# A change to a kernel

A Trainium2 kernel in raw Bass. Each change is traced through the code before it is run; then its result is given, and at the end why.

## The inputs

The reference program's inputs, by name, type and shape:

~~~text
x: float32 [64, 64, 256]
ctx_2048: float32 [64, 64, 256]
L0_ffn_w_r: float32 [256]
L0_ffn_b_r: float32 []
L0_ffn_w1: float32 [256, 1024]
L0_ffn_b1: float32 [1024]
L0_ffn_w2: float32 [1024, 256]
L0_ffn_b2: float32 [256]
L1_xattn_Wi: float32 [768, 16]
L1_xattn_bi: float32 [16]
L1_xattn_Wf: float32 [768, 16]
L1_xattn_bf: float32 [16]
L1_xattn_ln_scale: float32 [256]
L1_ffn_w1: float32 [1024, 256]
L1_ffn_b1: float32 [1024]
L1_ffn_ln_g: float32 [1024]
L1_ffn_ln_b: float32 [1024]
L1_ffn_w2: float32 [256, 1024]
L1_ffn_b2: float32 [256]
L2_xattn_Wq: float32 [256, 256]
L2_xattn_bq: float32 [256]
L2_xattn_Wk: float32 [256, 256]
L2_xattn_bk: float32 [256]
L2_xattn_Wv: float32 [256, 256]
L2_xattn_bv: float32 [256]
L2_xattn_Wo: float32 [256, 256]
L2_xattn_bo: float32 [256]
L2_ffn_w_gate: float32 [1024, 256]
L2_ffn_w_up: float32 [1024, 256]
L2_ffn_w_down: float32 [256, 1024]
L3_xattn_decay: float32 []
L3_xattn_W_in: float32 [256, 256]
L3_xattn_b_in: float32 [256]
L3_xattn_W_out: float32 [256, 256]
L3_xattn_b_out: float32 [256]
L3_xattn_gamma: float32 [256]
L3_xattn_beta: float32 [256]
L3_ffn_kernel: float32 [256, 256]
L3_ffn_bias: float32 [256]
~~~

## The kernel

This version passes the check below. Parts that the changes do not touch are left out, as marked.

~~~python
from contextlib import ExitStack
import numpy as np
import concourse.bass as bass
from concourse import mybir
ALU = mybir.AluOpType
ACT = mybir.ActivationFunctionType
AX = mybir.AxisListType
F32 = mybir.dt.float32
BF16 = mybir.dt.bfloat16
P = 128
B, L, D = 64, 64, 256
N = B * L
T = N // P
G = 4
NG = T // G
KC = D // P
FF = 4 * D
# ... lines 18 to 22 left out
MAGIC = 12582912.0
BIG = 1.0e30
class Scope:
    def __init__(self, nc, ctx, name):
        self.nc, self.ctx, self.name, self.sems = nc, ctx, name, []
        ctx.callback(self.close)
    def sb(self, name, shape, dt=F32):
        return self.ctx.enter_context(self.nc.sbuf_tensor(f"{self.name}_{name}", shape, dt))
    def ps(self, name, shape, dt=F32):
        return self.ctx.enter_context(self.nc.psum_tensor(f"{self.name}_{name}", shape, dt))
    def sem(self, name):
        self.sems.append(self.nc.alloc_semaphore(name=f"{self.name}_{name}"))
        return self.sems[-1]
# ... lines 36 to 39 left out
class Steps:
    def __init__(self, engine, done, per, i=0):
        self.engine, self.done, self.per, self.i, self.n = engine, done, per, i, 0
    def __call__(self, instruction):
        self.n += 1
        instruction.then_inc(self.done, 1)
        self.engine.wait_ge(self.done, self.i * self.per + self.n)
    def end(self):
        assert self.n == self.per, (self.n, self.per)
def held(engine, value):
    return value if isinstance(value, int) else engine.snap(value)
def spread(ap, dim, n):
    return ap.unsqueeze(dim).to_broadcast(list(ap.shape[:dim]) + [n] + list(ap.shape[dim:]))
def prepare(nc, io, X, CT, ident, zq, ck):
    with ExitStack() as ctx:
        s = Scope(nc, ctx, "prep")
        C = s.sb("C", [P, 2, G, D])
        Z = s.sb("Z", [P, G, D])
# ... lines 58 to 69 left out
        x_in, c_in = s.sem("x_in"), s.sem("c_in")
        stats_done, rstd_done, pool_step = s.sem("stats_done"), s.sem("rstd_done"), s.sem("pool_step")
        z_done = s.sem("z_done")
        z_part, z_rest, c_part, c_rest = s.sem("z_part"), s.sem("z_rest"), s.sem("c_part"), s.sem("c_rest")
        turned, ct_done = s.sem("turned"), s.sem("ct_done")
# ... lines 75 to 193 left out
def row_attention(nc, io, X, CT, identb, zq, ck, o_dram):
# ... lines 195 to 199 left out
    SCALE = float(DH0) ** -0.5
# ... lines 201 to 220 left out
        scores, maxed, pool_step, split, turned, row_out = (
            s.sem(x) for x in ("scores", "maxed", "pool_step", "split", "turned", "row_out"))
        row_in = [s.sem(f"row_in{b}") for b in range(2)]
        o_back = [s.sem(f"o_back{b}") for b in range(2)]
        shifted, exped, v_in, pv, o_out = (s.sem(x) for x in ("shifted", "exped", "v_in", "pv", "o_out"))
        to_dram, recip, scaled, added = (s.sem(x) for x in ("to_dram", "recip", "scaled", "added"))
# ... lines 227 to 305 left out
                def back(t, par):
                    sp.wait_ge(to_dram, t * 64 + 64)
                    if not isinstance(t, int) or t > 1:
                        sp.wait_ge(added, t * 16 - 16)
                    o = o_dram.rearrange("t q g c m -> (t q g) c m")[bass.ds(t * H2, H2)]
                    sp.dma_start(num[:, par], o[:, 0:DH0, :]).then_inc(o_back[par], 16)
                    sp.dma_start(den[:, par], spread(o[:, DH0, :], 1, DH0)).then_inc(o_back[par], 16)
# ... lines 313 to 483 left out
                def step(i, k, has_s=True, has_t=True):
                    t = i * 4 + k
                    past = not isinstance(i, int) or i > 0
                    if has_s:
                        for hh in range(H2):
                            max_of(t + 1, hh)
                    if past or k > 0:
                        invert(t - 1, (k + 1) % 2, i * 2 + (k - 1) // 2)
# ... lines 492 to 512 left out
def rounds(engine, step, last):
    step(0, 0)
    step(1, 1)
    with engine.Fori(1, NG // 2 - 1) as h:
        step(h * 2, 0)
        step(h * 2 + 1, 1)
    for g in range(NG - 2, last + 1):
        step(g, g % 2)
def is_group(g):
    return not isinstance(g, int) or 0 <= g < NG
# ... lines 523 to 525 left out
    def __init__(self, nc, s, X, eps=LN_EPS):
        self.nc, self.X, self.eps_value = nc, X, eps
# ... lines 528 to 533 left out
        self.set = s.sem("norm_set")
        self.stats_done, self.veps_done = s.sem("stats_done"), s.sem("veps_done")
        self.rstd_done, self.normed = s.sem("rstd_done"), s.sem("normed")
    def constants(self, pool):
        self.nc.gpsimd.memset(self.mhalf[:], -0.5).then_inc(self.set, 1)
        self.nc.gpsimd.memset(self.eps[:], self.eps_value).then_inc(self.set, 1)
        pool.wait_ge(self.set, 2)
    def on_pool(self, pool, g):
        pool.wait_ge(self.stats_done, g * G + G)
        self.nc.gpsimd.tensor_tensor(self.veps[:], self.mv[:, :, 1], self.eps[:], ALU.add).then_inc(self.veps_done, 1)
        pool.wait_ge(self.veps_done, g + 1)
        self.nc.gpsimd.tensor_tensor(self.rstd[:], self.veps[:], self.mhalf[:], ALU.pow).then_inc(self.rstd_done, 1)
    def on_vector(self, dve, g, Z):
        self.take_stats(dve, g)
        self.normalise(dve, g, Z)
# ... lines 549 to 560 left out
def selected_ffn(nc, io, X, ident):
    FC = FF // P
    SL = 2 * KEEP
    with ExitStack() as ctx:
        s = Scope(nc, ctx, "sffn")
        norm = Norm(nc, s, X)
        W1 = s.sb("W1", [P, KC, FF])
        W2 = s.sb("W2", [P, FC, D])
        b1 = s.sb("b1", [P, FC])
        b2 = s.sb("b2", [P, D])
        wr = s.sb("wr", [P, D])
        br = s.sb("br", [P, 1])
        Z = s.sb("Z", [P, 2, G, D])
        zw = s.sb("zw", [P, D])
        sc = s.sb("sc", [P, 2, G])
        same = s.sb("same", [P, P])
        own = s.sb("own", [P, L])
        before = s.sb("before", [P, L])
# ... lines 579 to 594 left out
        w_in, ready = s.sem("w_in"), s.sem("ready")
        steps, diag_done, rows_done, pick_done = (s.sem(x) for x in ("steps", "diag_done", "rows_done", "pick_done"))
        gathered, turned, xs_done, pt_done = (s.sem(x) for x in ("gathered", "turned", "xs_done", "pt_done"))
        hidden, gelued, put, os_done, scattered, x_done = (
            s.sem(x) for x in ("hidden", "gelued", "put", "os_done", "scattered", "x_done"))
        PER = 12
        with nc.Block() as block:
            @block.sync
            def _(sp):
                sp.dma_start(W1[:], io["L0_ffn_w1"].rearrange("(k p) f -> p k f", p=P)).then_inc(w_in, 16)
                sp.dma_start(W2[:], io["L0_ffn_w2"].rearrange("(k p) d -> p k d", p=P)).then_inc(w_in, 16)
                with nc.allow_non_contiguous_dma(reason="one column of biases for each chunk"):
                    sp.dma_start(b1[:], io["L0_ffn_b1"].rearrange("(k p) -> p k", p=P)).then_inc(w_in, 16)
                sp.dma_start(b2[:], spread(io["L0_ffn_b2"], 0, P)).then_inc(w_in, 16)
                sp.dma_start(wr[:], spread(io["L0_ffn_w_r"], 0, P)).then_inc(w_in, 16)
                sp.dma_start(br[:], spread(io["L0_ffn_b_r"], 0, P)).then_inc(w_in, 16)
                sp.wait_ge(w_in, 96)
# ... lines 612 to 635 left out
            def _(dve):
# ... lines 637 to 663 left out
                def back(g, w):
                    dve.wait_ge(put, g + 1)
                    dve.wait_ge(w_in, 96)
                    dve.wait_ge(scattered, g)
                    nc.vector.tensor_tensor(OS[:], psO[:], spread(b2[:], 1, 2), ALU.add).then_inc(os_done, 1)
                    dve.wait_ge(scattered, g + 1)
                    nc.vector.tensor_tensor(X[:, bass.ds(g * G, G), :], X[:, bass.ds(g * G, G), :], psX[:],
                                            ALU.add).then_inc(x_done, 1)
                pipeline(dve, front, back)
            @block.tensor
            def _(pe):
                def front(g, w):
# ... lines 676 to 682 stand in the diff
                        for j in range(G):
# ... lines 684 to 693 left out
                    for f in range(FC // 2):
                        if later(g, 1) or f > 1:
                            pe.wait_ge(gelued, g * FC + 2 * f - 2)
                        for ff in range(2):
                            c = 2 * f + ff
                            for k in range(KC):
# ... lines 700 to 705 stand in the diff
                        for c in range(FC):
                            mm = nc.tensor.matmul(psO[:, b, :], H[:, c, b * P:(b + 1) * P], W2[:, c, :],
# ... lines 708 to 711 left out
                    pe.wait_ge(x_done, g)
# ... lines 713 to 720 stand in the diff
                    act.wait_ge(gathered, g + 1)
                    nc.scalar.copy(XS[:], psG[:]).then_inc(xs_done, 1)
                    act.wait_ge(turned, g + 1)
# ... lines 724 to 726 left out
                    for c in range(FC):
# ... lines 728 to 730 left out
                        nc.scalar.activation(H[:, c, :], psH[:, (c // 2) % 2, c % 2, :], ACT.Gelu_apprx_tanh,
                                             bias=b1[:, c:c + 1]).then_inc(gelued, 1)
# ... lines 733 to 735 left out
HC = NH // KC
NP = NH // 2
# ... lines 738 to 756 stand in the diff
                for m in range(M):
                    for k in range(KC):
                        for c in range(KC):
                            mm = nc.tensor.transpose(psT[:, m, k, c * P:(c + 1) * P], W[:, m, c, k * P:(k + 1) * P],
                                                     ident[:])
                    mm.then_inc(turned, 1)
            @block.scalar
            def _(act):
                for m, (dram, WT) in enumerate(matrices):
# ... lines 766 to 775 stand in the diff
        self.psS = s.ps("psS", [P, KC, HC * L])
        self.psP = s.ps("psP", [P, 2, NP // 2, P])
        self.psO = s.ps("psO", [P, 512])
        self.set = s.sem("h_set")
# ... lines 780 to 792 stand in the diff
            if free[half] is not None:
# ... lines 794 to 829 left out
    def values(self, pe, g, w, j):
# ... lines 831 to 833 left out
        for i in range(NP):
            for b in range(2):
                mm = self.nc.tensor.matmul(self.psO[b * L:(b + 1) * L, i * 2 * VW:(i + 1) * 2 * VW],
                                           self.PT[:, j % 2, i, b * L:(b + 1) * L],
                                           self.VB[:, w, 2 * j + b, i].rearrange("p h d -> p (h d)"), start=True,
                                           stop=True, skip_group_check=True)
# ... lines 840 to 851 stand in the diff
        lscale = s.sb("lscale", [P, D])
        same, tri = s.sb("same", [P, P]), s.sb("tri", [P, P])
        own = s.sb("own", [P, L])
        mask = s.sb("mask", [P, HC, L], BF16)
        one = s.sb("one", [P, 1])
        Z = s.sb("Z", [P, G, D])
# ... lines 858 to 869 left out
        tw = s.sb("tw", [P, 13, G, NH])
# ... lines 871 to 881 stand in the diff
        with nc.Block() as block:
            @block.sync
            def _(sp):
# ... lines 885 to 891 left out
                sp.dma_start(gbias[:, NH:NG2], spread(io["L1_xattn_bf"], 0, P)).then_inc(w_in, 16)
# ... lines 893 to 898 stand in the diff
                    free = heads.free_after(sp, g)
                    sp.wait_ge(v_copied, vc)
                    for hp in range(2):
                        sp.dma_start(V2[hp * L:(hp + 1) * L], c_dram[:, bass.ds(b0, BG), :]).then_inc(v_in, 16)
# ... lines 903 to 905 left out
                    heads.expand(sp, g, lambda rows, c, half: CT[rows, c, bass.ds(starts[half], HG)], free)
                rounds(sp, lambda g, w: front(g, w) if is_group(g) else None, NG)
# ... lines 908 to 914 stand in the diff
# ... lines 915 to 958 left out
                rounds(pool, step, NG + 1)
# ... lines 960 to 965 stand in the diff
                dve.wait_ge(ready, READY)
                def front(g, w, i):
# ... lines 968 to 1113 left out
            def _(act):
# ... lines 1115 to 1144 left out
                def step(g, w):
                    bg, bw = g - 1, 1 - w
                    for i in range(G + 2):
# ... lines 1148 to 1159 left out
                        if is_group(g - 2) and i == TAIL_AT[0]:
# ... lines 1161 to 1163 left out
                            sc.activation(sq[:], cen[:], ACT.Square).then_inc(sq_done, 1)
                        if i == 2:
                            logarithms(g)
# ... lines 1167 to 1194 stand in the diff
            @block.vector
# ... lines 1196 to 1208 stand in the diff
                    step(nc.vector.tensor_scalar(W[:, m], W[:, m], inv[:, m:m + 1], MAGIC, ALU.mult, ALU.add))
                    step(nc.vector.tensor_scalar(W[:, m], W[:, m], MAGIC, 1.0, ALU.subtract, ALU.min))
                    nc.vector.tensor_scalar(R[:, m], W[:, m], -1.0, None, ALU.max).then_inc(ternary_done, 1)
                step.end()
            @block.tensor
            def _(pe):
# ... lines 1215 to 1219 left out
                for m, (dram, WT, scale) in enumerate(matrices):
# ... lines 1221 to 1223 left out
                    for half in range(2):
                        if m > 0:
                            pe.wait_ge(taken, 2 * m - 1 + half)
                        for n, (k, c) in enumerate(blocks[half * NB:half * NB + NB]):
                            mm = nc.tensor.transpose(psT[:, half, n, :], R[:, m, c * I + k * P:c * I + (k + 1) * P],
                                                     identb[:])
# ... lines 1230 to 1235 stand in the diff
                        act.wait_ge(turned, 2 * m + half + 1)
                        nc.scalar.copy(flat[:, half * NB * P:(half + 1) * NB * P],
                                       psT[:, half].rearrange("p n q -> p (n q)")).then_inc(taken, 1)
class Rounded:
    def __init__(self, nc, s, X, ident, rms_eps, floor):
        self.nc, self.ident, self.rms_eps, self.floor = nc, ident, rms_eps, floor
        self.norm = Norm(nc, s, X)
# ... lines 1243 to 1247 left out
        self.unit = s.sb("unit", [P, 2, G])
# ... lines 1249 to 1255 left out
        self.steps, self.rounded, self.turned, self.qt_done = (
            s.sem(x) for x in ("q_steps", "rounded", "q_turned", "qt_done"))
        self.set, self.rms_steps, self.r_done = s.sem("q_set"), s.sem("rms_steps"), s.sem("r_done")
        self.PER = 5 if rms_eps else 3
    def constants(self, pool):
        self.nc.gpsimd.memset(self.neg[:], -MAGIC).then_inc(self.set, 1)
        self.nc.gpsimd.memset(self.rms_e[:], self.rms_eps or 0.0).then_inc(self.set, 1)
        pool.wait_ge(self.set, 2)
        self.norm.constants(pool)
# ... lines 1265 to 1301 left out
    def on_tensor(self, pe, g):
        pe.wait_ge(self.rounded, g * G + G)
        pe.wait_ge(self.qt_done, g * KC)
        for k in range(KC):
            for j in range(G):
                mm = self.nc.tensor.transpose(self.psT[:, k, j * P:(j + 1) * P], self.ZM[:, j, k * P:(k + 1) * P],
                                              self.ident[:])
            mm.then_inc(self.turned, 1)
# ... lines 1310 to 1316 left out
        self.nc, self.X, self.identb, self.W2, self.w2_unit, self.eps = nc, X, identb, W2, w2_unit, eps
# ... lines 1318 to 1324 left out
        self.unit = s.sb("d_unit", [P, G])
# ... lines 1326 to 1328 left out
        self.magic = s.sb("magic", [P, 1])
# ... lines 1330 to 1334 left out
        self.set = s.sem("d_set")
# ... lines 1336 to 1339 left out
    def constants(self, pool):
        self.nc.gpsimd.memset(self.magic[:], MAGIC).then_inc(self.set, 1)
        self.nc.gpsimd.memset(self.mhalf[:], -0.5).then_inc(self.set, 1)
        pool.wait_ge(self.set, 2)
# ... lines 1344 to 1358 left out
        step = Steps(dve, self.steps, 6, g)
# ... lines 1360 to 1411 left out
def normed_ffn(nc, io, X, ident, identb):
    with ExitStack() as ctx:
        s = Scope(nc, ctx, "nffn")
# ... lines 1415 to 1422 stand in the diff
        uw = s.sb("uw", [P, G])
        stats = s.sb("stats2", [P, G, 2, 6])
        mv = s.sb("mv2", [P, G, 2])
# ... lines 1426 to 1445 stand in the diff
                        pool.wait_ge(agg, b * G + G)
                        nc.gpsimd.tensor_tensor(veps[:], mv[:, :, 1], q.norm.eps[:], ALU.add).then_inc(veps_done, 1)
                        pool.wait_ge(veps_done, b + 1)
# ... lines 1449 to 1455 left out
                    if is_group(b):
                        pool.wait_ge(down.x_done, b * G + G)
                        xs = X[:, bass.ds(b * G, G), :]
                        nc.gpsimd.tensor_tensor(xs, xs, spread(b2[:], 1, G), ALU.add).then_inc(b2_added, 1)
                q.on_pool(pool, 0)
                rounds(pool, step, NG)
# ... lines 1462 to 1468 stand in the diff
                    b, bw = g - 1, 1 - w
# ... lines 1470 to 1533 left out
            def _(act):
                def step(g, w):
# ... lines 1536 to 1551 left out
                    if is_group(g):
                        for j in range(G):
# ... lines 1554 to 1570 stand in the diff
        CG = s.sb("CG", [P, KC, G * P])
        mx = s.sb("mx", [P, 2, NH])
        rs = s.sb("rs", [P, 2, NH])
        AO = s.sb("AO", [P, 2, NH, DH])
# ... lines 1575 to 1594 stand in the diff
                    sp.wait_ge(v_used, vs)
                    sp.dma_start(CG[:], CT[:, :, bass.ds(at, G * P)]).then_inc(c_in, 16)
                    sp.wait_ge(taken, ks)
                    heads.expand(sp, g, lambda rows, c, half: KT[rows, c, half * HG:(half + 1) * HG], free)
# ... lines 1599 to 1607 stand in the diff
                    nc.gpsimd.tensor_tensor(xs, xs, spread(bo[:], 1, G), ALU.add).then_inc(bo_added, 1)
                def step(g, w):
                    if is_group(g + 1):
                        norm.on_pool(pool, g + 1)
                    if is_group(g - 1):
                        back(g - 1, 1 - w)
                norm.on_pool(pool, 0)
                rounds(pool, step, NG)
# ... lines 1616 to 1623 stand in the diff
                        dve.wait_ge(heads.valued, g * G - G)
# ... lines 1625 to 1629 left out
                def step(g, w):
                    bg = g - 1
                    for i in range(G + 2):
# ... lines 1633 to 1662 left out
                        if is_group(g + 1) and i == 3:
                            dve.wait_ge(used, g * 6 + 2)
                            norm.normalise(dve, g + 1, Z)
                norm.on_vector(dve, 0, Z)
# ... lines 1667 to 1673 stand in the diff
                        pe.wait_ge(v_taken, g * 2 * BG)
# ... lines 1675 to 1736 left out
                            project_out(bg, i - 2)
# ... lines 1738 to 1744 stand in the diff
                    for i in range(G + 2):
# ... lines 1746 to 1759 left out
                        if is_group(g) and i == 1:
                            if later(g, 2):
                                act.wait_ge(heads.scored, g * G - G)
                            for e in range(KC):
                                act.wait_ge(used, g * 6 + 3 + e)
                                nc.scalar.activation(heads.QT[:, w, e, :], psG[:, e, :], ACT.Identity,
                                                     bias=bq[:, e:e + 1]).then_inc(taken, 1)
                        if is_group(g) and i == 2:
                            for half in range(2):
                                act.wait_ge(heads.kx_in[half], g * 256)
                            for e in range(KC):
                                act.wait_ge(used, g * 6 + 5 + e)
                                nc.scalar.activation(KT[:, e, :], psG[:, e, :], ACT.Identity,
                                                     bias=bk[:, e:e + 1]).then_inc(taken, 1)
# ... lines 1774 to 1778 left out
def gated_ffn(nc, io, X, ident, identb):
    with ExitStack() as ctx:
# ... lines 1781 to 1783 left out
        W2 = s.sb("W2", [P, FF // P, D], BF16)
        ug, uu, u2 = s.sb("ug", [P, 1]), s.sb("uu", [P, 1]), s.sb("u2", [P, 1])
# ... lines 1786 to 1788 left out
        S = s.sb("S", [P, 2, HALF])
# ... lines 1790 to 1794 left out
        uw_done, up, gated, taken = (s.sem(x) for x in ("uw_done", "up", "gated", "taken"))
        with nc.Block() as block:
# ... lines 1797 to 1800 left out
                def step(g, w):
                    if is_group(g - 1):
                        down.power(pool, g - 1)
                    if is_group(g + 1):
                        q.on_pool(pool, g + 1)
# ... lines 1806 to 1867 left out
            def _(act):
                def step(g, w):
# ... lines 1870 to 1872 left out
                    for j in range(G):
# ... lines 1874 to 1876 left out
                        if is_group(g):
                            for h in range(2):
# ... lines 1879 to 1881 left out
                                nc.scalar.activation(S[:, h, :], psG[:, h, :], ACT.Silu,
                                                     scale=uwg[:, w, j:j + 1]).then_inc(gated, 1)
# ... lines 1884 to 1889 left out
def quantized_ffn(nc, io, X, ident, out):
    with ExitStack() as ctx:
# ... lines 1892 to 1894 left out
        W = s.sb("W", [P, KC, D], BF16)
        cols = s.sb("cols", [P, KC, 4])
        unit_w = s.sb("unit_w", [P, D])
        bias = s.sb("bias", [P, D])
        bq = s.sb("bq", [P, D])
# ... lines 1900 to 1902 left out
        Y = s.sb("Y", [P, 2, G, D])
# ... lines 1904 to 1916 stand in the diff
            @block.sync
            def _(sp):
                sp.dma_start(K[:], io["L3_ffn_kernel"].rearrange("(k p) f -> p k f", p=P)).then_inc(w_in, 16)
                sp.dma_start(bias[:], spread(io["L3_ffn_bias"], 0, P)).then_inc(w_in, 16)
                sp.wait_ge(w_in, 32)
                o = out.rearrange("(t u) l d -> (u l) t d", u=2)
                with sp.Fori(0, NG) as g:
                    sp.wait_ge(x_done, g + 1)
                    sp.dma_start(o[:, bass.ds(g * G, G), :], X[:, bass.ds(g * G, G), :]).then_inc(stored, 16)
                sp.wait_ge(stored, 16 * NG)
            @block.gpsimd
# ... lines 1928 to 1934 stand in the diff
                step = Steps(dve, k_steps, SETUP)
                dve.wait_ge(w_in, 32)
                dve.wait_ge(turned, 2)
# ... lines 1938 to 1951 left out
                dve.wait_ge(back_turned, 1)
                step(v.tensor_copy(W[:, 0, :], psW[:]))
# ... lines 1954 to 1984 stand in the diff
# ... lines 1985 to 1993 left out
                for k in range(KC):
                    if k == 1:
                        pe.wait_ge(k_steps, SETUP - 1)
                    for f in range(KC):
# ... lines 1998 to 2004 stand in the diff
                        if later(g, 1) or j > 1:
                            pe.wait_ge(scaled, t - 1)
                        for k in range(KC):
# ... lines 2008 to 2021 stand in the diff
        norm = Norm(nc, s, X)
        WI, WO = s.sb("WI", [P, KC, D]), s.sb("WO", [P, KC, D])
        WIT, WOT = s.sb("WIT", [P, KC, D]), s.sb("WOT", [P, KC, D])
        bi = s.sb("bi", [P, KC])
        bo = s.sb("bo", [L, D])
        gam, bet = s.sb("gam", [P, D]), s.sb("bet", [P, D])
# ... lines 2028 to 2038 left out
        Y = s.sb("Y", [P, 2, G, D])
# ... lines 2040 to 2078 left out
                def front(g, w):
                    norm.on_pool(pool, g)
                    pool.wait_ge(norm.normed, g * G + G)
                    if not later(g, 1):
                        pool.wait_ge(sum_in, 32)
                    nc.gpsimd.tensor_tensor(Y[:, w], Y[:, w], SM[:, bass.ds(g * G, G), :], ALU.add).then_inc(added, 1)
                def back(g, w):
                    pool.wait_ge(stats_done, g * G + G)
                    nc.gpsimd.tensor_tensor(veps[:], mv[:, :, 1], norm.eps[:], ALU.add).then_inc(veps_done, 1)
                    pool.wait_ge(veps_done, g + 1)
                    nc.gpsimd.tensor_tensor(rstd[:], veps[:], norm.mhalf[:], ALU.pow).then_inc(rstd_done, 1)
                    pool.wait_ge(normed, g * G + G)
                    nc.gpsimd.tensor_tensor(Y[:, w], Y[:, w], spread(gam[:], 1, G), ALU.mult).then_inc(gained, 1)
# ... lines 2092 to 2165 left out
            def _(act):
                act.wait_ge(w_in, 112)
                nc.scalar.activation(k[:, 0:1], decay[:], ACT.Exp, scale=-1.0).then_inc(expd, 1)
                for m, WT in enumerate((WIT, WOT)):
                    act.wait_ge(w_turned, m + 1)
                    nc.scalar.copy(WT[:], psW[:, m]).then_inc(w_copied, 1)
def mk_xattn_ffn_d4(nc, io, out):
# ... lines 2173 to 2176 left out
    with ExitStack() as ctx:
        s = Scope(nc, ctx, "all")
        X = s.sb("X", [P, T, D])
        CT = s.sb("CT", [P, KC, N])
        ident = s.sb("ident", [P, P])
        identb = s.sb("identb", [P, P], BF16)
        prepare(nc, io, X, CT, ident, zq, ck)
        with nc.Block() as block:
            @block.vector
            def _(dve):
# ... lines 2187 to 2195 stand in the diff
_INS = ["x", "ctx_2048", "L0_ffn_w_r", "L0_ffn_b_r", "L0_ffn_w1", "L0_ffn_b1", "L0_ffn_w2", "L0_ffn_b2",
# ... lines 2197 to 2201 left out
def kernel(**inputs):
# ... lines 2203 to 2207 left out
    arrays, io = {}, {}
    for name in _INS:
# ... lines 2210 to 2213 left out
        io[name] = nc.dram_tensor(f"in_{name}_dram", a.shape, _mybir.dt.from_np(a.dtype), kind="ExternalInput").ap()
# ... lines 2215 to 2218 left out
~~~

## The check

Each version is built for the chip and then run in the instruction-level simulator with its race detector on. The run must end, and the outputs must be finite and agree with the reference within bounds. A version can fail by a data race, a semaphore race, a deadlock, NaN or inf, wrong values, a read of memory that it has not written, or a refusal by the build. The simulator fills memory that was never written with NaN and refuses most reads of bytes that still belong to an earlier tile.

## Change 1, to the kernel above

~~~diff
--- before.py
+++ after.py
@@ -676,7 +676,7 @@
                     pe.wait_ge(diag_done, g + 1)
                     pe.wait_ge(pick_done, g)
                     nc.tensor.matmul(psR[:, :, 0:L], same[:], diag[:], start=True, stop=True).then_inc(rows_done, 1)
-                def back(g, w):
+                def gather_and_widen(g, w):
                     pe.wait_ge(pick_done, g + 1)
                     pe.wait_ge(xs_done, g)
                     for k in range(KC):
@@ -700,6 +700,7 @@
                                 mm = nc.tensor.matmul(psH[:, f % 2, ff, :], W1[:, k, c * P:(c + 1) * P], XS[:, k, :],
                                                       start=(k == 0), stop=(k == KC - 1))
                         mm.then_inc(hidden, 1)
+                def narrow_and_scatter(g):
                     pe.wait_ge(gelued, g * FC + FC)
                     pe.wait_ge(os_done, g)
                     for b in range(2):
@@ -713,8 +714,15 @@
                     for j in range(G):
                         mm = nc.tensor.matmul(psX[:, j, :], PT[:, j, :], OS[:, j // 2, :], start=True, stop=True)
                     mm.then_inc(scattered, 1)
+                def step(g, w):
+                    if is_group(g - 1):
+                        gather_and_widen(g - 1, 1 - w)
+                    if is_group(g):
+                        front(g, w)
+                    if is_group(g - 1):
+                        narrow_and_scatter(g - 1)
                 pe.wait_ge(ready, 14)
-                pipeline(pe, front, back)
+                rounds(pe, step, NG)
             @block.scalar
             def _(act):
                 def back(g, w):
@@ -738,19 +746,24 @@
 VW = DH + 1
 BG = 2 * G
 HG = G * P // 2
-def turn_weights(nc, name, ident, matrices):
+def turn_weights(nc, name, ident, matrices, loads=()):
     with ExitStack() as ctx:
         s = Scope(nc, ctx, name)
         M = len(matrices)
         W = s.sb("W", [P, M, KC, D])
         psT = s.ps("psT", [P, M, KC, D])
-        w_in, turned, taken = (s.sem(x) for x in ("w_in", "turned", "taken"))
+        w_in, turned, taken, side_in = (s.sem(x) for x in ("w_in", "turned", "taken", "side_in"))
         with nc.Block() as block:
             @block.sync
             def _(sp):
                 for m, (dram, WT) in enumerate(matrices):
                     sp.dma_start(W[:, m], dram.rearrange("(k p) d -> p k d", p=P)).then_inc(w_in, 16)
                 sp.wait_ge(w_in, 16 * M)
+                with nc.allow_non_contiguous_dma(reason="one column of biases for each chunk"):
+                    for tile, source in loads:
+                        sp.dma_start(tile[:], source).then_inc(side_in, 16)
+                if loads:
+                    sp.wait_ge(side_in, 16 * len(loads))
             @block.tensor
             def _(pe):
                 pe.wait_ge(w_in, 16 * M)
@@ -766,10 +779,8 @@
                     act.wait_ge(turned, m + 1)
                     nc.scalar.copy(WT[:], psT[:, m]).then_inc(taken, 1)
 class Heads:
-    def __init__(self, nc, s, ident):
-        self.nc, self.ident = nc, ident
-        self.KX = s.sb("KX", [P, 2, KC, HC, HG])
-        self.VB = s.sb("VB", [P, 2, BG, NP, 2, VW])
+    def __init__(self, nc, s, ident, KX, VB):
+        self.nc, self.ident, self.KX, self.VB = nc, ident, KX, VB
         self.QT = s.sb("QT", [P, 2, KC, G * P])
         self.PB = s.sb("PB", [P, 2, NH, L])
         self.PT = s.sb("PT", [P, 2, NP, P])
@@ -780,13 +791,14 @@
         self.kx_in = [s.sem(f"kx_in{w}") for w in range(2)]
         self.scored, self.s_taken, self.weighted, self.turned, self.pt_done, self.valued, self.o_taken = (
             s.sem(x) for x in ("scored", "s_taken", "weighted", "p_turned", "pt_done", "valued", "o_taken"))
-    def constants(self, pool):
+    def zeros_and_ones(self, pool):
         gp = self.nc.gpsimd
-        gp.memset(self.KX[:], 0.0).then_inc(self.set, 1)
         gp.memset(self.VB[:], 0.0).then_inc(self.set, 1)
-        pool.wait_ge(self.set, 2)
+        pool.wait_ge(self.set, 1)
         gp.memset(self.VB[0:L, :, :, :, 0, DH:], 1.0).then_inc(self.set, 1)
         gp.memset(self.VB[L:P, :, :, :, 1, DH:], 1.0).then_inc(self.set, 1)
+        pool.wait_ge(self.set, 3)
+        gp.memset(self.KX[:, 0], 0.0).then_inc(self.set, 1)
         pool.wait_ge(self.set, 4)
     def expand(self, sp, g, keys, free):
         for half in range(2):
@@ -840,12 +852,12 @@
         mm.then_inc(self.valued, 1)
     def out(self):
         return self.psO[:, 0:NH * VW].rearrange("p (h d) -> p h d", d=VW)
-def gated_attention(nc, io, X, CT, ident, identb):
+def gated_attention(nc, io, X, CT, ident, identb, KX, VB):
     NG2 = 2 * NH
     with ExitStack() as ctx:
         s = Scope(nc, ctx, "gatt")
         norm = Norm(nc, s, X)
-        heads = Heads(nc, s, ident)
+        heads = Heads(nc, s, ident, KX, VB)
         heads.s_taken = heads.weighted
         WZ, WK_, WV_, WC = (s.sb(x, [P, KC, NG2]) for x in ("WZ", "WK", "WV", "WC"))
         gbias = s.sb("gbias", [P, NG2])
@@ -871,11 +883,11 @@
         psA = s.ps("psA", [P, 2, HC * L])
         psG = s.ps("psG", [P, 512])
         (w_in, ready, wc_steps, cg_in, v_in, used, g_used, taken, v_copied, f_steps, f_exp, f_ln, da_done,
-         a_spread, maxed, a_taken, d_done, t_steps, e_done, sq_done, v_ln, r_done, scaled, x_done) = (
+         a_spread, maxed, a_taken, d_done, t_steps, e_done, sq_done, v_ln, r_done, scaled, x_done, kx_set) = (
              s.sem(x) for x in (
                  "w_in", "ready", "wc_steps", "cg_in", "v_in", "used", "g_used", "taken", "v_copied", "f_steps",
                  "f_exp", "f_ln", "da_done", "a_spread", "maxed", "a_taken", "d_done", "t_steps", "e_done",
-                 "sq_done", "v_ln", "r_done", "scaled", "x_done"))
+                 "sq_done", "v_ln", "r_done", "scaled", "x_done", "kx_set"))
         READY = 15
         FPER, TPER = 6, 19
         TAIL_AT = (0, 1, 3)
@@ -893,6 +905,7 @@
                 sp.dma_start(lscale[:], spread(io["L1_xattn_ln_scale"], 0, P)).then_inc(w_in, 16)
                 sp.wait_ge(w_in, 144)
                 sp.wait_ge(heads.set, 4)
+                sp.wait_ge(kx_set, 1)
                 c_dram = io["ctx_2048"].rearrange("b t d -> t b d")
                 def front(g, w):
                     at, b0, vc = (held(sp, v) for v in (g * (G * P), g * BG, g * 2))
@@ -908,7 +921,7 @@
             @block.gpsimd
             def _(pool):
                 gp = nc.gpsimd
-                heads.constants(pool)
+                heads.zeros_and_ones(pool)
                 norm.constants(pool)
                 step = Steps(pool, ready, READY)
                 select = lambda out, op, fill, base, cm, pattern: step(gp.affine_select(
@@ -960,6 +973,7 @@
             @block.vector
             def _(dve):
                 v = nc.vector
+                v.memset(KX[:, 1], 0.0).then_inc(kx_set, 1)
                 dve.wait_ge(w_in, 144)
                 v.tensor_tensor(WC[:], WK_[:], WV_[:], ALU.add).then_inc(wc_steps, 1)
                 dve.wait_ge(heads.set, 4)
@@ -1167,28 +1181,33 @@
                         if is_group(g) and i == 4:
                             place_values(g, w)
                 rounds(act, step, NG + 1)
-def ternary(nc, name, identb, matrices):
+def ternary(nc, name, identb, matrices, loads=()):
     NB = 8
     with ExitStack() as ctx:
         s = Scope(nc, ctx, name)
         M = len(matrices)
         W = s.sb("W", [P, M, FF * D // P])
         R = s.sb("R", [P, M, FF * D // P], BF16)
+        scratch = s.sb("scratch", [P, M, FF * D // P], BF16)
         ones = s.sb("ones", [P, P])
         rowsum = s.sb("rowsum", [P, M])
         inv = s.sb("inv", [P, M])
         psum = s.ps("psum", [P, M])
         psT = s.ps("psT", [P, 2, NB, P], BF16)
-        w_in, set_, steps, summed, totalled, ternary_done, turned, taken = (
-            s.sem(x) for x in ("w_in", "set", "steps", "summed", "totalled", "ternary", "turned", "taken"))
+        set_, steps, summed, totalled, ternary_done, turned, taken, side_in = (
+            s.sem(x) for x in ("set", "steps", "summed", "totalled", "ternary", "turned", "taken", "side_in"))
+        w_in = [s.sem(f"w_in{m}") for m in range(M)]
         with nc.Block() as block:
             @block.sync
             def _(sp):
                 for m, (dram, WT, scale) in enumerate(matrices):
                     I = dram.shape[1]
                     sp.dma_start(W[:, m].rearrange("p (c i) -> p c i", i=I),
-                                 dram.rearrange("(c p) i -> p c i", p=P)).then_inc(w_in, 16)
-                    sp.wait_ge(w_in, 16 * m + 16)
+                                 dram.rearrange("(c p) i -> p c i", p=P)).then_inc(w_in[m], 16)
+                for tile, source in loads:
+                    sp.dma_start(tile[:], source).then_inc(side_in, 16)
+                if loads:
+                    sp.wait_ge(side_in, 16 * len(loads))
             @block.gpsimd
             def _(pool):
                 nc.gpsimd.memset(ones[:], 1.0).then_inc(set_, 1)
@@ -1196,13 +1215,7 @@
             def _(dve):
                 step = Steps(dve, steps, 4 * M)
                 for m, (dram, WT, scale) in enumerate(matrices):
-                    dve.wait_ge(w_in, 16 * m + 16)
-                    nc.vector.tensor_reduce(rowsum[:, m:m + 1], W[:, m], AX.X, ALU.add,
-                                            apply_absolute_value=True).then_inc(summed, 1)
-                for m, (dram, WT, scale) in enumerate(matrices):
-                    dve.wait_ge(totalled, m + 1)
-                    if m == 0:
-                        dve.wait_ge(totalled, M)
+                    dve.wait_ge(totalled, M)
                     step(nc.vector.tensor_scalar(scale[:, 0:1], psum[:, m:m + 1], 1.0 / (FF * D), 1e-5, ALU.mult,
                                                  ALU.max))
                     step(nc.vector.reciprocal(inv[:, m:m + 1], scale[:, 0:1]))
@@ -1230,6 +1243,10 @@
                         mm.then_inc(turned, 1)
             @block.scalar
             def _(act):
+                for m in range(M):
+                    act.wait_ge(w_in[m], 16)
+                    nc.scalar.activation(scratch[:, m], W[:, m], ACT.Abs, accum_out=rowsum[:, m:m + 1]).then_inc(
+                        summed, 1)
                 for m, (dram, WT, scale) in enumerate(matrices):
                     flat = WT[:].rearrange("p k o -> p (k o)")
                     for half in range(2):
@@ -1415,8 +1432,10 @@
         W1 = s.sb("W1", [P, KC, FF], BF16)
         W2 = s.sb("W2", [P, FF // P, D], BF16)
         u1, u2 = s.sb("u1", [P, 1]), s.sb("u2", [P, 1])
-        ternary(nc, "nffn_weights", identb, [(io["L1_ffn_w1"], W1, u1), (io["L1_ffn_w2"], W2, u2)])
         b1, gam, bet, b2 = s.sb("b1", [P, FF]), s.sb("gam", [P, FF]), s.sb("bet", [P, FF]), s.sb("b2", [P, D])
+        ternary(nc, "nffn_weights", identb, [(io["L1_ffn_w1"], W1, u1), (io["L1_ffn_w2"], W2, u2)],
+                [(tile, spread(io["L1_ffn_" + x], 0, P)) for tile, x in ((b1, "b1"), (gam, "ln_g"), (bet, "ln_b"),
+                                                                         (b2, "b2"))])
         H = s.sb("H", [P, 2, G, FF])
         q = Rounded(nc, s, X, ident, 1e-5, 1e-5)
         down = Down(nc, s, X, identb, W2, u2, 1e-5)
@@ -1426,20 +1445,14 @@
         rstd = s.sb("rstd2", [P, G])
         veps = s.sb("veps2", [P, G])
         psH = s.ps("psH", [P, 2, HALF])
-        (b_in, uw_done, up, affined, silued, gelued, agg, veps_done, rstd_done, normed, gained, shifted, b2_added) = (
-            s.sem(x) for x in ("b_in", "uw_done", "up", "affined", "silued", "gelued", "agg2", "veps2_done",
+        (uw_done, up, affined, silued, gelued, agg, veps_done, rstd_done, normed, gained, shifted, b2_added) = (
+            s.sem(x) for x in ("uw_done", "up", "affined", "silued", "gelued", "agg2", "veps2_done",
                                "rstd2_done", "normed2", "gained", "shifted", "b2_added"))
         with nc.Block() as block:
-            @block.sync
-            def _(sp):
-                for tile, name in ((b1, "b1"), (gam, "ln_g"), (bet, "ln_b"), (b2, "b2")):
-                    sp.dma_start(tile[:], spread(io["L1_ffn_" + name], 0, P)).then_inc(b_in, 16)
-                sp.wait_ge(b_in, 64)
             @block.gpsimd
             def _(pool):
                 q.constants(pool)
                 down.constants(pool)
-                pool.wait_ge(b_in, 64)
                 def step(g, w):
                     b, bw = g - 1, 1 - w
                     if is_group(b):
@@ -1462,7 +1475,6 @@
             @block.vector
             def _(dve):
                 v = nc.vector
-                dve.wait_ge(b_in, 64)
                 def step(g, w):
                     if is_group(g):
                         v.tensor_scalar(uw[:], q.unit[:, w], u1[:, 0:1], None, ALU.mult).then_inc(uw_done, 1)
@@ -1554,17 +1566,19 @@
                             act.wait_ge(silued, g * G + j + 1)
                             nc.scalar.activation(H[:, w, j], H[:, w, j], ACT.Gelu).then_inc(gelued, 1)
                 rounds(act, step, NG)
-def softmax_attention(nc, io, X, CT, ident):
+def softmax_attention(nc, io, X, CT, ident, KX, VB):
     V_AT = [[], [], [], [0, 1, 2], [3, 4, 5], [6, 7]]
     with ExitStack() as ctx:
         s = Scope(nc, ctx, "satt")
         WQ, WK, WV, WO = (s.sb(x, [P, KC, D]) for x in ("WQ", "WK", "WV", "WO"))
-        turn_weights(nc, "satt_wqk", ident, [(io["L2_xattn_Wq"], WQ), (io["L2_xattn_Wk"], WK)])
-        turn_weights(nc, "satt_wvo", ident, [(io["L2_xattn_Wv"], WV), (io["L2_xattn_Wo"], WO)])
-        norm = Norm(nc, s, X)
-        heads = Heads(nc, s, ident)
         bq, bk = s.sb("bq", [P, KC]), s.sb("bk", [P, KC])
         bv, bo = s.sb("bv", [P, D]), s.sb("bo", [P, D])
+        turn_weights(nc, "satt_weights", ident,
+                     [(io["L2_xattn_W" + x], W) for x, W in (("q", WQ), ("k", WK), ("v", WV), ("o", WO))],
+                     [(b, io["L2_xattn_b" + x].rearrange("(k p) -> p k", p=P)) for x, b in (("q", bq), ("k", bk))]
+                     + [(b, spread(io["L2_xattn_b" + x], 0, P)) for x, b in (("v", bv), ("o", bo))])
+        norm = Norm(nc, s, X)
+        heads = Heads(nc, s, ident, KX, VB)
         Z = s.sb("Z", [P, G, D])
         ZT = s.sb("ZT", [P, KC, G * P])
         KT = s.sb("KT", [P, KC, G * P])
@@ -1575,20 +1589,13 @@
         AT = s.sb("AT", [P, 2, KC, P])
         psG = s.ps("psG", [P, 2, 512])
         psF = s.ps("psF", [P, 512])
-        (b_in, c_in, used, taken, v_used, v_taken, maxed, subbed, inverted, ao_done, ao_turned, at_done, projected,
+        (c_in, used, taken, v_used, v_taken, maxed, subbed, inverted, ao_done, ao_turned, at_done, projected,
          x_done, bo_added) = (s.sem(x) for x in (
-             "b_in", "c_in", "used", "taken", "v_used", "v_taken", "maxed", "subbed", "inverted", "ao_done",
+             "c_in", "used", "taken", "v_used", "v_taken", "maxed", "subbed", "inverted", "ao_done",
              "ao_turned", "at_done", "projected", "x_done", "bo_added"))
         with nc.Block() as block:
             @block.sync
             def _(sp):
-                with nc.allow_non_contiguous_dma(reason="one column of biases for each chunk"):
-                    sp.dma_start(bq[:], io["L2_xattn_bq"].rearrange("(k p) -> p k", p=P)).then_inc(b_in, 16)
-                    sp.dma_start(bk[:], io["L2_xattn_bk"].rearrange("(k p) -> p k", p=P)).then_inc(b_in, 16)
-                sp.dma_start(bv[:], spread(io["L2_xattn_bv"], 0, P)).then_inc(b_in, 16)
-                sp.dma_start(bo[:], spread(io["L2_xattn_bo"], 0, P)).then_inc(b_in, 16)
-                sp.wait_ge(b_in, 64)
-                sp.wait_ge(heads.set, 4)
                 def front(g, w):
                     at, vs, ks = (held(sp, v) for v in (g * (G * P), g * BG, g * 6 + 6))
                     free = heads.free_after(sp, g)
@@ -1599,9 +1606,7 @@
                 rounds(sp, lambda g, w: front(g, w) if is_group(g) else None, NG)
             @block.gpsimd
             def _(pool):
-                heads.constants(pool)
                 norm.constants(pool)
-                pool.wait_ge(b_in, 64)
                 def back(g, w):
                     pool.wait_ge(x_done, g * G + G)
                     xs = X[:, bass.ds(g * G, G), :]
@@ -1616,8 +1621,6 @@
             @block.vector
             def _(dve):
                 v = nc.vector
-                dve.wait_ge(heads.set, 4)
-                dve.wait_ge(b_in, 64)
                 def values_of(g, w, b):
                     dve.wait_ge(v_used, g * BG + b + 1)
                     if b == 0 and later(g, 2):
@@ -1667,7 +1670,6 @@
                 rounds(dve, step, NG)
             @block.tensor
             def _(pe):
-                pe.wait_ge(heads.set, 4)
                 def z_turned(g):
                     pe.wait_ge(norm.normed, g * G + G)
                     for k in range(KC):
@@ -1738,7 +1740,6 @@
                 rounds(pe, step, NG)
             @block.scalar
             def _(act):
-                act.wait_ge(b_in, 64)
                 SCALE = float(DH) ** -0.5
                 def step(g, w):
                     bg = g - 1
@@ -1904,13 +1905,14 @@
         YR = s.sb("YR", [P, G, D])
         q = Rounded(nc, s, X, ident, None, 1e-35)
         ymax, yunit, yinv = s.sb("ymax", [P, G]), s.sb("yunit", [P, G]), s.sb("yinv", [P, G])
+        magic = s.sb("magic", [P, 1])
         psK = s.ps("psK", [P, KC, D])
         psW = s.ps("psW", [P, D])
         psU = s.ps("psU", [P, D])
         psY = s.ps("psY", [P, 2, 512])
-        (w_in, set_, k_steps, turned, back_turned, spread_out, up, scaled, y_steps,
+        (w_in, set_, k_steps, turned, back_turned, spread_out, up, scaled, y_steps, rounded,
          x_done, stored) = (s.sem(x) for x in ("w_in", "set", "k_steps", "turned", "back_turned", "spread_out",
-                                               "up", "scaled", "y_steps", "x_done",
+                                               "up", "scaled", "y_steps", "y_rounded", "x_done",
                                                "stored"))
         SETUP = 20
         with nc.Block() as block:
@@ -1928,7 +1930,9 @@
             def _(pool):
                 nc.gpsimd.memset(ones[:], 1.0).then_inc(set_, 1)
                 q.constants(pool)
-                pipeline(pool, lambda g, w: q.on_pool(pool, g), lambda g, w: None)
+                nc.gpsimd.memset(magic[:], MAGIC).then_inc(set_, 1)
+                q.on_pool(pool, 0)
+                rounds(pool, lambda g, w: q.on_pool(pool, g + 1) if is_group(g + 1) else None, NG - 1)
             @block.vector
             def _(dve):
                 v = nc.vector
@@ -1954,31 +1958,36 @@
                 dve.wait_ge(back_turned, 2)
                 step(v.tensor_copy(W[:, 1, :], psW[:]))
                 step.end()
-                def back(g, w):
+                def step(g, w):
+                    y = Y[:, w]
+                    step = Steps(dve, y_steps, 5, g)
+                    if is_group(g + 1):
+                        q.on_vector(dve, g + 1, 1 - w, 0)
+                        q.on_vector(dve, g + 1, 1 - w, 1)
                     for j in range(G):
-                        t = g * G + j
-                        dve.wait_ge(up, t + 1)
-                        v.scalar_tensor_tensor(Y[:, w, j], psY[:, j % 2, 0:D], q.unit[:, w, j:j + 1], unit_w[:],
+                        dve.wait_ge(up, g * G + j + 1)
+                        v.scalar_tensor_tensor(y[:, j], psY[:, j % 2, 0:D], q.unit[:, w, j:j + 1], unit_w[:],
                                                ALU.mult, ALU.mult).then_inc(scaled, 1)
                     dve.wait_ge(scaled, g * G + G)
-                    step = Steps(dve, y_steps, 7, g)
-                    y = Y[:, w]
                     step(v.tensor_tensor(y, y, spread(bq[:], 1, G), ALU.add))
-                    step(v.tensor_scalar(y, y, 0.0, None, ALU.max))
                     step(v.tensor_reduce(ymax[:], y, AX.X, ALU.max))
+                    dve.wait_ge(x_done, g)
                     step(v.tensor_scalar(yunit[:], ymax[:], 1e-35, 1.0 / 127.0, ALU.max, ALU.mult))
                     step(v.reciprocal(yinv[:], yunit[:]))
-                    step(v.tensor_tensor(YR[:], y, spread(yinv[:], 2, D), ALU.mult))
-                    step(v.tensor_scalar(YR[:], YR[:], MAGIC, MAGIC, ALU.add, ALU.subtract))
+                    if is_group(g + 1):
+                        q.on_vector(dve, g + 1, 1 - w, 2)
+                    dve.wait_ge(rounded, g * G + G)
+                    step(v.tensor_scalar(YR[:], YR[:], MAGIC, 0.0, ALU.subtract, ALU.max))
                     step.end()
                     for j in range(G):
                         x = X[:, g * G + j, :]
                         m = v.scalar_tensor_tensor(x, YR[:, j], yunit[:, j:j + 1], x, ALU.mult, ALU.add)
                     m.then_inc(x_done, 1)
-                def front(g, w):
-                    for part in range(4):
-                        q.on_vector(dve, g, w, part)
-                pipeline(dve, front, back)
+                    if is_group(g + 1):
+                        q.on_vector(dve, g + 1, 1 - w, 3)
+                for part in range(4):
+                    q.on_vector(dve, 0, 0, part)
+                rounds(dve, step, NG - 1)
             @block.tensor
             def _(pe):
                 pe.wait_ge(w_in, 32)
@@ -1998,7 +2007,8 @@
                         mm = nc.tensor.transpose(psW[:, f * P:(f + 1) * P], KT[:, f, k * P:(k + 1) * P], ident[:])
                     mm.then_inc(back_turned, 1)
                 pe.wait_ge(k_steps, SETUP)
-                def back(g, w):
+                def step(g, w):
+                    q.on_tensor(pe, g)
                     pe.wait_ge(q.qt_done, g * KC + KC)
                     for j in range(G):
                         t = g * G + j
@@ -2008,14 +2018,20 @@
                             mm = nc.tensor.matmul(psY[:, j % 2, 0:D], q.QT[:, w, k, j * P:(j + 1) * P], W[:, k, :],
                                                   start=(k == 0), stop=(k == KC - 1))
                         mm.then_inc(up, 1)
-                pipeline(pe, lambda g, w: q.on_tensor(pe, g), back)
+                rounds(pe, step, NG - 1)
             @block.scalar
             def _(act):
-                def front(g, w):
+                def step(g, w):
                     if later(g, 2):
                         act.wait_ge(up, g * G - G)
                     q.on_scalar(act, g, w)
-                pipeline(act, front, lambda g, w: None)
+                    act.wait_ge(y_steps, g * 5 + 4)
+                    act.wait_ge(x_done, g)
+                    for j in range(G):
+                        nc.scalar.activation(YR[:, j], Y[:, w, j], ACT.Identity, bias=magic[:, 0:1],
+                                             scale=yinv[:, j:j + 1]).then_inc(rounded, 1)
+                act.wait_ge(set_, 2)
+                rounds(act, step, NG - 1)
 def summary_mix(nc, io, X, CT, ident, sums):
     with ExitStack() as ctx:
         s = Scope(nc, ctx, "mix")
@@ -2187,9 +2203,13 @@
                 nc.vector.tensor_copy(identb[:], ident[:])
         row_attention(nc, io, X, CT, identb, zq, ck, o_dram)
         selected_ffn(nc, io, X, ident)
-        gated_attention(nc, io, X, CT, ident, identb)
-        normed_ffn(nc, io, X, ident, identb)
-        softmax_attention(nc, io, X, CT, ident)
+        with ExitStack() as inner:
+            s = Scope(nc, inner, "heads")
+            KX = s.sb("KX", [P, 2, KC, HC, HG])
+            VB = s.sb("VB", [P, 2, BG, NP, 2, VW])
+            gated_attention(nc, io, X, CT, ident, identb, KX, VB)
+            normed_ffn(nc, io, X, ident, identb)
+            softmax_attention(nc, io, X, CT, ident, KX, VB)
         gated_ffn(nc, io, X, ident, identb)
         summary_mix(nc, io, X, CT, ident, sums)
         quantized_ffn(nc, io, X, ident, out)
~~~

### Trace

1. The hunks in order.
- selected_ffn PE: `back` is split into gather_and_widen and narrow_and_scatter, run by `rounds(pe, step, NG)`; psR, psG, psH, psO, psX.
- turn_weights: new `loads` and `side_in`; called once with M=4.
- Heads: KX and VB are passed in; Pool zeroes VB and KX[:,0].
- gated_attention: DVE zeroes KX[:,1], new `kx_set`.
- ternary: `w_in[m]` per matrix, `side_in`, `scratch`; rowsum moves to an ACT Abs with accum_out.
- normed_ffn, softmax_attention: `b_in` and the `heads.set` waits go; biases load in the earlier Block.
- quantized_ffn: new `magic`, `rounded`; the DVE step is rewritten; rounding moves to ACT; `rounds` on four engines.
- Top level: KX and VB live across three phases.

2. `rounds` coverage. T=32, NG=8. Steps 0 and 1, Fori(1,3) gives 2 to 5, then 6 to last. last=7 covers groups 0 to 7; last=8 adds the trailing step. Inside Fori, g+1 ≤ 6 is a valid group.

3. selected_ffn PE order: front(0); gather(0), front(1), narrow(0); gather(1), front(2), narrow(1); step 8 has no front. Can front(1) block narrow(0)? It needs `diag_done` ≥ 2 and `pick_done` ≥ 1. DVE back(0) needs `put` from narrow(0), so DVE front(1) must precede back(0). `pipeline` is left out. psR reuse keeps `pe.wait_ge(pick_done, g)`. No cycle is printed.

4. turn_weights with M=4. psT is 4×2×256×4 = 8192 bytes, four banks of eight, matrix m in bank m. ACT reads bank m after `turned` ≥ m+1 while PE writes bank m+1. `side_in` is awaited at 64 = 4×16, and SP ends the Block on it. The removed `b_in` waits are replaced by that Block boundary, which the weights WQ to WO already rely on; ternary's four loads likewise end at 64.

5. KX and VB. Pool: VB zero (set=1), wait 1, two ones memsets (3), wait 3, KX[:,0] zero (4), wait 4. Every wait is a full count. DVE zeroes KX[:,1] as its first instruction; SP waits `kx_set` ≥ 1 before any expand, and PE scores depend on `kx_in` after that. In softmax the zeros and ones must survive gated_attention; expand and place_values are left out. The new Heads has fresh semaphores and nobody waits on its `set`.

6. SBUF in ternary for gated_ffn (matrix count left out; ug, uu, u2 suggest 3). X 32 KiB, CT 32 KiB; W 8 KiB per matrix, R 4, scratch 4: 48 KiB for three. Far under the limit. In normed_ffn, KX and VB now stay live; NH and DH are left out, so the total cannot be formed.

7. ternary rowsum. ACT waits `w_in[m]` ≥ 16, one semaphore per in-flight DMA. `summed` goes up M times as before. DVE overwrites W[:,m] after `totalled` ≥ M, which follows `summed` through the PE lines (left out), so after ACT's read and the DMA. Each scratch[:,m] is distinct. Whether accum_out starts from zero, the Trainium skill does not say.

8. quantized_ffn, `set_`. Pool increments it for `ones` (1), then after `q.constants` waits, for `magic` (2). ACT waits 2, the full count. A PE wait on 1 would sit in left-out lines; two Pool waits lie between the two increments.

9. DVE step count: add, reduce, tensor_scalar, reciprocal, tensor_scalar = 5, matching `Steps(dve, y_steps, 5, g)`. ACT waits `y_steps` ≥ 5g+4: g=0 gives 4, g=7 gives 39, the reciprocal. `rounded` reaches 4g+4, which DVE awaits. Counts agree.

10. Values. Relu moves after rounding: ymax is clamped by `max 1e-35`, so yunit equals the old one. round(y·yinv) then `max 0` equals the old result up to FMA rounding. If a whole row were negative, yinv ≈ 1.27e37 and y·yinv overflows only for |y| > 26; an all-negative row of 256 is improbable.

11. YR, yinv, yunit. ACT writes YR(g) after `x_done` ≥ g, closing the read by the X update of g−1. DVE writes yinv(g) after `rounded` ≥ 4g was awaited in step g−1. yunit(g) follows `dve.wait_ge(x_done, g)`. `x_done` hangs on the last of four DVE instructions only, unchanged, and the VectorE queue is strict FIFO per the Trainium skill, "PSUM — Partial Sum Buffer". Y[:,w] written at g was last read by ACT at g−2, covered by `rounded`. The DVE reads y in the reduce while ACT has not started; afterwards DVE leaves y alone. ymax(g) overwrite follows the awaited step of g−1.

12. Deadlock trace. DVE: parts 0 to 3 of group 0; step 0: parts 0,1 of group 1; wait `up`. PE step 0: `rounded`(q) ≥ 4, transposes, wait `qt_done` ≥ 2, which ACT on_scalar(0) gives; matmuls j=0,1, then j=2 waits `scaled` ≥ 1, given by DVE. Pool on_pool(1) needs only stats of group 1, and possibly later parts; ACT rounds group 0 after `y_steps` ≥ 4; DVE part 2, then waits `rounded` ≥ 4; part 3 of group 1. PE step 1 needs q.rounded ≥ 8. If q.rounded comes from DVE part 3, it arrives. `self.neg` is −MAGIC as a [P,1]-style constant, which suggests an ACT or Pool use; its user is left out. If part 1 of group g+1 waited on `turned` of g (ZM reuse), PE gives it without DVE. If part 1 waited on on_scalar(g+1), ACT would be held at `y_steps`; lines 1265 to 1301 decide and are left out.

13. q.unit[:, 1−w] is written for g+1 while q.unit[:,w] is read: different halves. The last reader of half 1−w was step g−1, awaited through `scaled`. Stats of group g+1 read X of g+1, untouched by the update of g. QT[:,w] reuse: `act.wait_ge(up, g*G−G)` at g=2 is 4, group 0 done. psT reuse: `qt_done` ≥ 2g. psY slot j%2 is one bank each; t waits `scaled` ≥ t−1, so t−2 has been read.

14. `magic` legality. ACT Identity with [P,1] fp32 bias and scale pointers in SBUF, SBUF to SBUF: the Trainium skill, "ScalarE: Activation LUTs", allows pointer scale and bias. Consecutive ACT writes go to distinct YR[:,j]. Inside DVE `step`, the local name `step` shadows the function harmlessly, since the function never refers to itself.

15. Weighing. No printed line yields a certain fault. Possible ones, in order met: accum_out behaviour in ternary, SBUF space in normed_ffn with KX and VB live, stale pattern in KX or VB for softmax, a race or cycle in the hidden Rounded parts. The riskiest new access is ACT's write of YR and read of yinv, closed by `act.wait_ge(x_done, g)` and `act.wait_ge(y_steps, g * 5 + 4)`. The forecast is a pass.

Verdict before the run: it passes the check (chance of passing: 62 in 100).

### Result

The version passed the check.

## Why change 1 passed

A near version failed with a data race:

~~~text
RaceCondition: Serialization hazard (Pool instruction with Q7 core 0 writing SBUF partitions 64-79 then Pool instruction with Q7 core 4 writing SBUF partitions 64-79): the earlier instruction is Pool instruction #533 and engine Pool is only synchronized with Pool instructions through #531 when the current instruction issues; two Q7 cores both reading, or both writing, the same 16 SBUF partitions at the same time can corrupt data and hang the Pool engine (seen on trn2 hardware). Make the Pool engine wait for the earlier instruction's completion before it issues the current one.
Earlier instruction:
[cut]
~~~

From that version to this one:

~~~diff
--- before.py
+++ after.py
@@ -798,4 +798,5 @@
         gp.memset(self.VB[0:L, :, :, :, 0, DH:], 1.0).then_inc(self.set, 1)
         gp.memset(self.VB[L:P, :, :, :, 1, DH:], 1.0).then_inc(self.set, 1)
+        pool.wait_ge(self.set, 3)
         gp.memset(self.KX[:, 0], 0.0).then_inc(self.set, 1)
         pool.wait_ge(self.set, 4)
~~~

The place most easily broken is the end of `zeros_and_ones`, which this change wrote. `gp.memset(self.VB[L:P, :, :, :, 1, DH:], 1.0)` starts at partition 64. Q7 cores are counted from the operand's start partition, so core 0 writes partitions 64-79. The next Pool instruction, `gp.memset(self.KX[:, 0], 0.0)`, starts at partition 0, where core 4 writes 64-79.

The rule is stated by the message: two cores writing the same 16 partitions at once is a hazard. It counts partitions, so VB and KX being different tensors does not help. The Trainium skill, "GPSIMD Engine Reference", adds that consecutive Pool instructions are no barrier between cores.

`pool.wait_ge(self.set, 3)` closes it: one zero memset plus two ones memsets makes 3, the full count.

The near version lacks only that line, and its message fits. It names core 0, then core 4, on 64-79. Pool is synchronized through #531, likely the VB zeroing awaited at 1; #533 is likely the upper-half memset. The two ones memsets need no wait between them, since they cover partitions 0-63 and 64-127.

In the old `constants` the upper-half memset came last, followed by `pool.wait_ge(self.set, 4)`, and both zeroing memsets started at partition 0. The message reports the hazard as seen on trn2; neither version was run on a chip.

The trace in hindsight. Step 5 came nearest the deciding line: it counted `set` as 1, 3, 4 and listed the wait on 3. It never asked what that wait prevents, so the core hazard went unnamed, and step 15 named ACT's write of YR as the riskiest access.

Steps 3, 5, 6, 7, 8 and 12 rested on left-out lines; step 10's improbable all-negative row was a guess about data.

For this run the pass settles space with KX and VB live, the survival of the zeros and ones into softmax_attention, the hidden `Rounded` parts and `pipeline` order, and the accum_out row sums in the simulator. The accumulator's start value on the chip is not run.

To carry over. When a change reorders or adds Pool compute instructions, compare the start partitions of neighbours: if they differ and both write the same 16 partitions, even of different tensors, a wait by Pool that covers the earlier instruction's completion, or an explicit drain, must stand between them.
